# A change to a kernel

A Trainium2 kernel in Tile for eight cores. Each change is traced through the code before it is run; then its result is given, and at the end why.

## The inputs

From the reference program:

~~~python
kernel_name = 'mk_seq_preln_d1_jaxref_r8_322291'
~~~

The reference program's inputs, by name, type and shape, before any split over the cores:

~~~text
L0_attn_x: bfloat16 [16, 512, 128]
L0_attn_Wq: bfloat16 [128, 128]
L0_attn_bq: bfloat16 [128]
L0_attn_Wk: bfloat16 [128, 128]
L0_attn_bk: bfloat16 [128]
L0_attn_Wv: bfloat16 [128, 128]
L0_attn_bv: bfloat16 [128]
L0_attn_Wo: bfloat16 [128, 128]
L0_attn_bo: bfloat16 [128]
L0_attn_relative_k: bfloat16 [255, 8]
L0_attn_relative_v: bfloat16 [255, 8]
L0_ffn_router_w: bfloat16 [128, 8]
L0_ffn_router_b: bfloat16 [8]
L0_ffn_w1: bfloat16 [8, 128, 256]
L0_ffn_b1: bfloat16 [8, 256]
L0_ffn_w2: bfloat16 [8, 256, 128]
L0_ffn_b2: bfloat16 [8, 128]
L0_ffn_sw1: bfloat16 [2, 128, 256]
L0_ffn_sb1: bfloat16 [2, 256]
L0_ffn_sw2: bfloat16 [2, 256, 128]
L0_ffn_sb2: bfloat16 [2, 128]
~~~

## The kernel

This version passes the check below.

~~~python
import math
import concourse.bass as bass
from concourse import mybir
from concourse.masks import make_identity
BF = mybir.dt.bfloat16
F32 = mybir.dt.float32
ACT = mybir.ActivationFunctionType
ALU = mybir.AluOpType
AX = mybir.AxisListType
ENG = mybir.EngineType
OFF = 505
UW = 1024
KW = 890
SCALE = 1.0 / math.sqrt(8.0)
def input_shard_spec():
    return {"L0_attn_x": ("core_a", None, None)}
def lstat(li):
    return 8 * (li // 2) + li % 2
def kernel(tc, ins, outs):
    nc = tc.nc
    PE, DVE, SC, PL, SP = nc.tensor, nc.vector, nc.scalar, nc.gpsimd, nc.sync
    out = outs[0]
    x = ins["L0_attn_x"]
    pid = nc.partition_id()
    q = pid % 4
    from contextlib import ExitStack
    es = ExitStack()
    with es:
        cst = es.enter_context(tc.sbuf_pool(name="cst", bufs=1))
        dram = es.enter_context(tc.tile_pool(name="dram", bufs=1, space=bass.MemoryType.DRAM))
        apool = es.enter_context(tc.sbuf_pool(name="apool", bufs=8))
        fes = ExitStack()
        fr = fes.enter_context(tc.sbuf_pool(name="fr", bufs=1))
        es.enter_context(tc.manual_schedule(engines={ENG.PE, ENG.Activation, ENG.DVE, ENG.Pool}))
        def mm(o, l, r, start, stop=True):
            return PE.matmul(o, l, r, start=start, stop=stop, skip_group_check=True)
        rk, rv = ins["L0_attn_relative_k"], ins["L0_attn_relative_v"]
        xt = fr.tile([128, 4, 8, 128], BF, name="xt")
        xv = x.rearrange("b (c p) d -> c p b d", p=128)
        wnat = fr.tile([128, 4, 128], BF, name="wnat")
        brow = cst.tile([1, 128], BF, name="brow")
        rkn = fr.tile([128, 2, 8], BF, name="rkn")
        def row(n):
            return ins[n].rearrange("(o d) -> o d", o=1)
        SP.dma_start(out=xt[:, 0], in_=xv[0])
        SC.dma_start(out=rkn[:, 0, :], in_=rk[0:128, :])
        SC.dma_start(out=rkn[0:127, 1, :], in_=rk[128:255, :])
        SP.dma_start(out=wnat[:, 0, :], in_=ins["L0_attn_Wk"][:, :])
        SP.dma_start(out=wnat[:, 1, :], in_=ins["L0_attn_Wq"][:, :])
        SP.dma_start(out=brow[0:1, :], in_=row("L0_attn_bq"))
        for c in range(1, 4):
            SP.dma_start(out=xt[:, c], in_=xv[c])
        SP.dma_start(out=wnat[:, 2, :], in_=ins["L0_attn_Wv"][:, :])
        SP.dma_start(out=wnat[:, 3, :], in_=ins["L0_attn_Wo"][:, :])
        QL = cst.tile([128, 3, 8, 8, 8, 4], BF, name="QL")
        ones = cst.tile([128, 8], BF, name="ones")
        DVE.memset(ones[:], 1.0)
        warm = cst.tile([128, 8], F32, name="warm")
        SC.activation(warm[:], ones[:], ACT.Exp)
        neghalf = cst.tile([128, 8], F32, name="neghalf")
        DVE.memset(neghalf[:], -0.5)
        euler = cst.tile([128, 8], F32, name="euler")
        DVE.memset(euler[:], math.e)
        ident = cst.tile([128, 128], BF, name="ident")
        make_identity(nc, ident[:])
        for c in range(2):
            DVE.memset(QL[:, c].rearrange("p l k b i -> p (l k b i)"), 0.0)
        extv = dram.tile([1024, 9], BF, name="extv")
        PL.dma_start(out=extv[0:129, 0:8], in_=rv[0:1, :].broadcast_to([129, 8]))
        PL.dma_start(out=extv[129:384, 0:8], in_=rv[:, :])
        PL.dma_start(out=extv[384:639, 0:8], in_=rv[:, :])
        PL.dma_start(out=extv[639:1024, 0:8], in_=rv[254:255, :].broadcast_to([385, 8]))
        PL.dma_start(out=extv[:, 8:9].rearrange("(p s) o -> p s o", p=128), in_=ones[:].unsqueeze(2))
        wbase = 6 - 2 * q
        maskh = cst.tile([128, 8], F32, name="maskh")
        DVE.tensor_reduce(maskh[:], ident[:].rearrange("p (f k d) -> p k f d", f=2, k=8), AX.XY, ALU.add)
        maskg = cst.tile([128, 4], F32, name="maskg")
        DVE.tensor_reduce(maskg[:], ident[:].rearrange("p (j g d) -> p g j d", j=4, g=4), AX.XY, ALU.add)
        selb = cst.tile([128, 8, 128], BF, name="selb")
        def build_selb():
            idv = ident[:].rearrange("p (f b k) -> p b f k", f=2, b=8)
            for b in range(8):
                PL.tensor_copy(selb[:, b, :].rearrange("p (m d) -> p m d", d=8).rearrange("p (f k) d -> p f k d", f=2),
                               idv[:, b].unsqueeze(3).broadcast_to([128, 2, 8, 8]))
        psS = es.enter_context(tc.psum_pool(name="psS", bufs=3))
        psA = es.enter_context(tc.psum_pool(name="psA", bufs=1))
        def ps2(dt=F32, n=1024):
            return psS.tile([128, n], dt, name="S")
        flip = [0]
        def ps1(dt=F32):
            flip[0] ^= 1
            return psA.tile([128, 512 if dt is F32 else 1024], dt, name="av" if flip[0] else "ar")
        wT = cst.tile([128, 4, 128], BF, name="wT")
        wc = fr.tile([128, 3, 128], BF, name="wc")
        wnm = fr.tile([128, 3], F32, name="wnm")
        wj = fr.tile([128, 128], BF, name="wj")
        bcol = cst.tile([128, 2], F32, name="bcol")
        xn = fr.tile([128, 4, 8, 128], BF, name="xn")
        xnT = fr.tile([128, 4, 1024], BF, name="xnT")
        KT = cst.tile([128, 4, 8, 128], BF, name="KT")
        KT2 = cst.tile([128, 2, 8, 128], BF, name="KT2")
        V = cst.tile([128, 4, 8, 128], BF, name="V")
        xnTo = fr.tile([128, 4, 8, 16, 2], BF, name="xnTo")
        Qall = fr.tile([128, 4, 8, 32], BF, name="Qall")
        Qli = fr.tile([128, 3, 8, 8, 4], BF, name="Qli")
        Qd = dram.tile([3, 128, 256], BF, name="Qd")
        Qx = cst.tile([128, 8, 8, 128], BF, name="Qx")
        stt = fr.tile([128, 4, 8, 6], F32, name="stt")
        rstd1 = fr.tile([128, 4, 8], F32, name="rstd1")
        var1 = fr.tile([128, 4, 8], F32, name="var1")
        def center(i):
            SC.activation(wj[:], wnat[:, i, :], ACT.Copy, scale=-1.0 / 128, accum_out=wnm[:, i:i + 1])
            SC.activation(wc[:, i, :], wnat[:, i, :], ACT.Identity, bias=wnm[:, i:i + 1])
        def bn(c, lo, hi):
            for i in range(lo, hi):
                DVE.bn_stats(stt[:, c, i, :], xt[:, c, i, :])
        def variance(pool, st, v, n, shape):
            d = pool.tile([128, *shape], F32, name=n + "d")
            sv = pool.tile([128, *shape], F32, name=n + "s")
            at = [slice(None)] * (1 + len(shape))
            DVE.tensor_tensor(d[:], st[(*at, 1)], st[(*at, 4)], ALU.subtract)
            DVE.scalar_tensor_tensor(sv[:], st[(*at, 2)], 128e-5, st[(*at, 5)], ALU.add, ALU.add)
            DVE.scalar_tensor_tensor(d[:], d[:], 0.25, d[:], ALU.mult, ALU.mult)
            DVE.scalar_tensor_tensor(v, sv[:], 1.0 / 128, d[:], ALU.mult, ALU.add)
        def chunk_var(c):
            variance(fr, stt[:, c], var1[:, c], f"a{c}", [8])
        def chunk_rstd(c):
            PL.tensor_tensor(rstd1[:, c], var1[:, c], neghalf[:], ALU.pow)
        def scale_x(eng, c, lo, hi):
            if eng is SC:
                for i in range(lo, hi):
                    SC.activation(xn[:, c, i, :], xt[:, c, i, :], ACT.Copy, scale=rstd1[:, c, i:i + 1])
            else:
                eng.tensor_tensor(xn[:, c, lo:hi, :], xt[:, c, lo:hi, :], rstd1[:, c, lo:hi].unsqueeze(2).broadcast_to([128, hi - lo, 128]), ALU.mult)
        def trans(c, hf, ev):
            p = ps1(BF)
            for i in range(4):
                PE.transpose(p[:, 128 * i:128 * i + 128], xn[:, c, 4 * hf + i, :], ident[:])
            ev(xnT[:, c, 512 * hf:512 * hf + 512], p[:, 0:512])
        def own(c):
            DVE.tensor_copy(xnTo[:, c].unsqueeze(3), xnT[:, c].rearrange("p (b i q e) -> p b i q e", b=8, i=16, q=4)[:, :, :, bass.ds(q, 1), :])
        def qproj(c):
            p = ps1()
            mm(p[:, 0:256], wT[:, 1, :], xnTo[:, c].rearrange("p b i e -> p (b i e)"), True)
            DVE.tensor_scalar(Qall[:, c].rearrange("p b l -> p (b l)"), p[:, 0:256], bcol[:, 0:1], None, ALU.add)
        def kproj(c, hf, ev):
            p = ps1()
            mm(p[:, 0:512], wT[:, 0, :], xnT[:, c, 512 * hf:512 * hf + 512], True)
            ev(KT[:, c, 4 * hf:4 * hf + 4, :].rearrange("p b r -> p (b r)"), p[:, 0:512])
        def kt2(c):
            DVE.tensor_scalar(KT2[:, c - 2].rearrange("p b r -> p (b r)"), KT[:, c].rearrange("p b r -> p (b r)"), bcol[:, 1:2], None, ALU.add)
        def qx(eng, c, lo, hi):
            for k in range(lo, hi):
                if eng is SC:
                    SC.activation(Qx[:, k, :, 32 * c:32 * c + 32], Qall[:, c], ACT.Copy, scale=maskh[:, k:k + 1])
                else:
                    eng.tensor_scalar(Qx[:, k, :, 32 * c:32 * c + 32], Qall[:, c], maskh[:, k:k + 1], None, ALU.mult)
        def rowpos(l):
            return 16 * (l // 2) + 8 * (1 - l % 2)
        def ql(c):
            PL.tensor_copy(Qli[:, c - 1], Qall[:, c].rearrange("p b (i l) -> p l b i", l=8))
            SP.dma_start(out=Qd[c - 1], in_=Qli[:, c - 1].rearrange("p l b i -> p (l b i)"))
            qv = Qd[c - 1].rearrange("(f k d) (l m) -> f l d k m", f=2, k=8, l=8)
            for l in range(8):
                for f in range(2):
                    SP.dma_start(out=QL[64 * f + rowpos(l):64 * f + rowpos(l) + 8, c - 1, l].rearrange("p k b i -> p k (b i)"), in_=qv[f, l])
        def chunk_v(c, hf):
            p = ps1()
            for i in range(4):
                mm(p[:, 128 * i:128 * i + 128], xnT[:, c, 512 * hf + 128 * i:512 * hf + 128 * i + 128], wT[:, 2, :], i == 0)
            DVE.tensor_tensor(V[:, c, 4 * hf:4 * hf + 4, :], p[:, 0:512].rearrange("p (t d) -> p t d", d=128),
                              bvb[:].unsqueeze(1).broadcast_to([128, 4, 128]), ALU.add)
        RkW = fr.tile([128, 1024], BF, name="RkW")
        RkT = cst.tile([128, 1024], BF, name="RkT")
        RkS = cst.tile([128, 1024], BF, name="RkS")
        extkr = fr.tile([128, 2, 16, 8], BF, name="extkr")
        kd = dram.tile([8, 1024], BF, name="kd")
        DVE.tensor_copy(extkr[:, 0], rkn[:, 0, :].unsqueeze(1).broadcast_to([128, 16, 8]))
        DVE.tensor_copy(extkr[0:127, 1], rkn[0:127, 1, :].unsqueeze(1).broadcast_to([127, 16, 8]))
        cp = DVE.tensor_copy
        prk = ps1(BF)
        PE.transpose(prk[:, 0:128], extkr[:, 0].rearrange("p h d -> p (h d)"), ident[:])
        PE.transpose(prk[:, 128:255], extkr[0:127, 1].rearrange("p h d -> p (h d)"), ident[0:127, 0:127])
        center(0)
        center(1)
        bn(0, 0, 8)
        chunk_var(0)
        chunk_rstd(0)
        DVE.tensor_copy(RkW[:, 384:639], prk[:, 0:255])
        PL.tensor_copy(RkW[:, 129:384], RkW[:, 384:639])
        PL.tensor_copy(RkW[:, 0:129], RkW[:, 384:385].broadcast_to([128, 129]))
        PL.tensor_copy(RkW[:, 639:1024], RkW[:, 638:639].broadcast_to([128, 385]))
        pw = ps1(BF)
        for i in range(2):
            PE.transpose(pw[:, 128 * i:128 * i + 128], wc[:, i, :], ident[:])
        PE.transpose(pw[:, 256:257], brow[:], ident[0:1, 0:1])
        DVE.tensor_scalar(wT[:, 0, :], pw[:, 0:128], SCALE, None, ALU.mult)
        DVE.tensor_copy(wT[:, 1, :], pw[:, 128:256])
        DVE.tensor_copy(bcol[:, 0:1], pw[:, 256:257])
        bn(1, 0, 6)
        scale_x(DVE, 0, 0, 6)
        scale_x(SC, 0, 6, 8)
        DVE.tensor_copy(bcol[:, 1:2], RkW[:, 638:639])
        trans(0, 0, cp)
        trans(0, 1, SC.copy)
        bn(1, 6, 8)
        chunk_var(1)
        chunk_rstd(1)
        DVE.tensor_copy(RkT[:, 0:1018], RkW[:, bass.ds(wbase, 1018)])
        own(0)
        bn(2, 0, 2)
        qproj(0)
        kproj(0, 0, SC.copy)
        kproj(0, 1, SC.copy)
        qx(DVE, 0, 0, 6)
        qx(SC, 0, 6, 8)
        PL.memset(QL[:, 2].rearrange("p l k b i -> p (l k b i)"), 0.0)
        SP.dma_start(out=kd[:, :], in_=RkW[0:8, :])
        for lh in range(4):
            ksrc = kd[:, bass.ds(wbase + (24 - 8 * lh), 993)]
            for f in range(2):
                SP.dma_start(out=RkS[64 * f + 16 * lh:64 * f + 16 * lh + 16, 25:1017],
                             in_=bass.AP(ksrc.tensor, ksrc.offset, [[1, 2], [1024, 8], [1, 992]]))
        bvb = cst.tile([128, 128], BF, name="bvb")
        SP.dma_start(out=bvb[:], in_=row("L0_attn_bv").broadcast_to([128, 128]))
        RV = cst.tile([128, KW, 9], BF, name="RV")
        vsrc = extv[bass.ds(wbase, KW + 127), :]
        SP.dma_start(out=RV[:].rearrange("p k d -> p (k d)"), in_=bass.AP(vsrc.tensor, vsrc.offset, [[9, 128], [1, KW * 9]]))
        def late_loads():
            bob = cst.tile([128, 128], BF, name="bob")
            SP.dma_start(out=bob[:], in_=row("L0_attn_bo").broadcast_to([128, 128]))
            xo = fr.tile([128, 4, 256], BF, name="xo")
            xov = x.rearrange("b (lb i q e) d -> lb b i q (e d)", lb=4, q=4, e=2)
            for lb in range(4):
                SP.dma_start(out=xo[:, lb, :].rearrange("p (o f) -> p o f", o=1), in_=xov[lb][:, :, bass.ds(q, 1), :])
            return bob, xo
        w1 = cst.tile([128, 10, 256], BF, name="w1")
        w2 = cst.tile([128, 10, 2, 128], BF, name="w2")
        rw = cst.tile([128, 8], BF, name="rw")
        rbb = cst.tile([128, 8], BF, name="rbb")
        b1n = cst.tile([20, 128], BF, name="b1n")
        b2n = cst.tile([10, 128], BF, name="b2n")
        def ffn_loads():
            SP.dma_start(out=w1[:, 0:2, :], in_=ins["L0_ffn_sw1"].rearrange("e d h -> d e h"))
            SP.dma_start(out=w2[:, 0:2], in_=ins["L0_ffn_sw2"].rearrange("e (c h) d -> h e c d", c=2))
            SP.dma_start(out=w1[:, 2:10, :], in_=ins["L0_ffn_w1"].rearrange("e d h -> d e h"))
            SP.dma_start(out=w2[:, 2:10], in_=ins["L0_ffn_w2"].rearrange("e (c h) d -> h e c d", c=2))
            SP.dma_start(out=rw[:], in_=ins["L0_ffn_router_w"][:, :])
            SP.dma_start(out=rbb[:], in_=row("L0_ffn_router_b").broadcast_to([128, 8]))
            SP.dma_start(out=b1n[0:4, :], in_=ins["L0_ffn_sb1"].rearrange("e (c h) -> (e c) h", c=2))
            SP.dma_start(out=b1n[4:20, :], in_=ins["L0_ffn_b1"].rearrange("e (c h) -> (e c) h", c=2))
            SP.dma_start(out=b2n[0:8, :], in_=ins["L0_ffn_b2"][:, :])
            SP.dma_start(out=b2n[8:10, :], in_=ins["L0_ffn_sb2"][:, :])
        xres = cst.tile([128, 4, 2, 128], F32, name="xres")
        ocs = [cst.tile([128, 8, 32], F32, name=f"oc{i}") for i in range(2)]
        ocn = cst.tile([128, 4, 2, 8, 16], BF, name="ocn")
        R = cst.tile([128, 128], F32, name="R")
        Rb = cst.tile([128, 128], BF, name="Rb")
        orel = cst.tile([128, 8, 32], BF, name="orel")
        OT = cst.tile([32, 8, 2, 8, 8], BF, name="OT")
        Ats = {}
        AVt = {}
        def pair(lb, c, s):
            if (lb, c) not in Ats:
                At = apool.tile([128, 32, 128], BF, name="At")
                Ats[(lb, c)] = At
            A = Ats[(lb, c)]
            lh, bq = s // 2, s % 2
            skip = 128 * c - (128 * lb + 64 * lh + 63) >= 127
            li0 = 32 * lb + 16 * lh
            S = psS.tile([128, 2, 512], F32, name="S")
            Sv = S[:].rearrange("p f (l b k) -> p f b l k", l=16, b=4)
            for b4 in range(4):
                b = 4 * bq + b4
                for f in range(2):
                    lo = 64 * f
                    kk = (KT2[lo:lo + 64, c - 2, b, :] if skip else KT[lo:lo + 64, c, b, :])
                    mm(Sv[:, f, b4], kk, Qx[lo:lo + 64, :, b, li0:li0 + 16].rearrange("p k l -> p l k"), b4 == 0)
            if not skip and lb == 0:
                for l in range(16):
                    u0 = 128 * c - lstat(li0 + l) + OFF
                    for f in range(2):
                        lo = 64 * f
                        mm(S[:, f, 32 * l:32 * l + 32], RkT[lo:lo + 64, u0:u0 + 128],
                           Qx[lo:lo + 64, :, 4 * bq:4 * bq + 4, li0 + l].rearrange("p k b -> p b k"), False)
            elif not skip:
                for g in range(2):
                    I = li0 // 8 + g
                    u0 = 128 * c - 32 * I + OFF
                    for f in range(2):
                        lo = 64 * f
                        mm(S[:, f, 256 * g:256 * g + 256], RkS[lo:lo + 64, u0:u0 + 128],
                           QL[lo:lo + 64, I // 4 - 1, :, :, 4 * bq:4 * bq + 4, I % 4].rearrange("p l k b -> p l b k"), False)
            SC.activation(A[:, 16 * lh:16 * lh + 16, :].rearrange("p l (f b m) -> p f l b m", f=2, b=2)[:, :, :, bq, :],
                          S[:].rearrange("p f (l m) -> p f l m", l=16), ACT.Exp)
        def av_part(lb, bq, c, alt=False):
            if c == 0:
                AVt[bq] = psS.tile([128, 4, 32, 4], F32, name="S") if alt else psA.tile([128, 4, 32, 4], F32, name="av")
            av = AVt[bq]
            A = Ats[(lb, c)][:].rearrange("p l (f b k) -> p f b l k", f=2, b=8)
            for b4 in range(4):
                b = 4 * bq + b4
                for j in range(4):
                    mm(av[32 * j:32 * j + 32, b4], V[:, c, b, 32 * j:32 * j + 32],
                       A[:, j // 2, b, :, 4 * (j % 2):4 * (j % 2) + 4], b4 == 0 and c == 0)
            if c == 3:
                o = ocs[lb % 2][:, 4 * bq:4 * bq + 4, :]
                DVE.tensor_scalar(o, av[:, :, :, 0], maskg[:, 0:1], None, ALU.mult)
                for g in range(1, 4):
                    DVE.scalar_tensor_tensor(o, av[:, :, :, g], maskg[:, g:g + 1], o, ALU.mult, ALU.add)
        def ar_part(lb, c, h):
            if c == 0 and h == 0:
                AVt["ar"] = psA.tile([128, 32, 9], F32, name="ar")
            ar = AVt["ar"]
            for l in range(16 * h, 16 * h + 16):
                kk = 128 * c - lstat(32 * lb + l) + OFF
                mm(ar[:, l, :], Ats[(lb, c)][:, l, :], RV[:, kk, :], l == 0 and c == 0)
            if c == 3 and h == 1:
                sl = slice(32 * lb, 32 * lb + 32)
                DVE.reciprocal(R[:, sl], ar[:, :, 8])
                DVE.tensor_tensor(orel[:].rearrange("p d l -> p l d"), ar[:, :, 0:8],
                                  R[:, sl].unsqueeze(2).broadcast_to([128, 32, 8]), ALU.mult)
                DVE.tensor_copy(Rb[:, sl], R[:, sl])
        def t1_part(lb, alt=False):
            t1 = (psS.tile([128, 2048], BF, name="S")[0:32, 0:1024].rearrange("p (d f b k) -> p d f b k", d=8, f=2, b=8) if alt
                  else psA.tile([32, 8, 2, 8, 8], BF, name="ar"))
            for d in range(8):
                PE.transpose(t1[:, d].rearrange("p f b k -> p (f b k)"), orel[:, d, :], ident[:])
            for f in range(2):
                DVE.tensor_copy(OT[:, :, f].rearrange("p b k d -> p d b k"), t1[:, :, f])
        def t2_part(lb, alt=False):
            sl = slice(32 * lb, 32 * lb + 32)
            oc = ocs[lb % 2]
            t2 = psS.tile([128, 1024], F32, name="S") if alt else psA.tile([128, 512], F32, name="ar")
            rel = t2[:, 256:384].bitcast(BF)
            for b in range(8):
                mm(t2[:, 32 * b:32 * b + 32], selb[:, b, :], Rb[:, sl], b == 0)
            for b in range(8):
                PE.transpose(rel[:, 32 * b:32 * b + 32], OT[:, b].rearrange("p f k d -> p (f k d)"), ident[0:32, 0:32])
            DVE.tensor_tensor(oc[:], oc[:], t2[:, 0:256].rearrange("p (b l) -> p b l", b=8), ALU.mult)
            DVE.tensor_tensor(ocn[:, lb].rearrange("p e b i -> p b i e"), oc[:].rearrange("p b (i e) -> p b i e", e=2),
                              rel.rearrange("p (b i e) -> p b i e", b=8, e=2), ALU.add)
        def vproj(c):
            chunk_v(c, 0)
            chunk_v(c, 1)
        def wv2():
            p = ps1(BF)
            PE.transpose(p[:, 0:128], wc[:, 2, :], ident[:])
            PE.transpose(p[:, 128:256], wnat[:, 3, :], ident[:])
            DVE.tensor_copy(wT[:, 2:4, :].rearrange("p a b -> p (a b)"), p[:, 0:256])
        hold = {}
        def xo_load():
            hold["bob"], hold["xo"] = late_loads()
        def residual():
            PL.tensor_tensor(xres[:], hold["xo"][:].rearrange("p b (e d) -> p b e d", e=2),
                             hold["bob"][:].unsqueeze(1).unsqueeze(1).broadcast_to([128, 4, 2, 128]), ALU.add)
            PL.tensor_scalar(w2[:, 0:2], w2[:, 0:2], 0.5, None, ALU.mult)
        def norm_x(c):
            scale_x(DVE, c, 0, 6)
            scale_x(PL, c, 6, 8)
        b1T = cst.tile([128, 20], F32, name="b1T")
        def bias1():
            p = ps1(BF)
            PE.transpose(p[:, 0:20], b1n[:], ident[0:20, 0:20])
            DVE.tensor_copy(b1T[:], p[:, 0:20])
        L = {}
        def open_late():
            fes.close()
            lt = es.enter_context(tc.sbuf_pool(name="lt", bufs=1, reuse_waits="tile"))
            L["hpool"] = es.enter_context(tc.sbuf_pool(name="hpool", bufs=6, reuse_waits="tile"))
            for n, sh, dt in (("x1", [4, 2, 128], F32), ("xn2", [8, 128], BF), ("xn2T", [8, 128], BF), ("comb", [8, 8], F32), ("combb", [8, 8], BF),
                              ("st2", [8, 6], F32), ("v2", [8], F32), ("m2", [8], F32), ("g", [8, 8], F32), ("m8", [8, 8], F32), ("sel", [8, 8], F32),
                              ("pr", [2, 8], F32), ("dif", [8], F32), ("vd", [8], F32), ("vs", [8], F32)):
                L[n] = lt.tile([128, *sh], dt, name=n)
            L["cT"] = lt.tile([10, 1024], BF, name="cT")
            PL.memset(L["cT"][:], 0.5)
            L["osb"] = [lt.tile([128, 2, 2, 128], BF, name=f"osb{i}") for i in range(2)]
            L["every"] = [lt.tile([128, 8, 512], BF, name=f"every{i}") for i in range(2)]
        def post1(lb):
            x1, st2, v2, m2, d, sv = L["x1"], L["st2"], L["v2"], L["m2"], L["vd"], L["vs"]
            p = ps2()
            for e in range(2):
                mm(p[:, 128 * e:128 * e + 128], ocn[:, lb, e].rearrange("p b i -> p (b i)"), wT[:, 3, :], e == 0)
            DVE.tensor_tensor(x1[:, lb], p[:, 0:256].rearrange("p (e d) -> p e d", e=2), xres[:, lb], ALU.add)
            t = slice(2 * lb, 2 * lb + 2)
            for e in range(2):
                DVE.bn_stats(st2[:, 2 * lb + e, :], x1[:, lb, e, :])
            DVE.tensor_tensor(d[:, t], st2[:, t, 1], st2[:, t, 4], ALU.subtract)
            DVE.scalar_tensor_tensor(sv[:, t], st2[:, t, 2], 128e-5, st2[:, t, 5], ALU.add, ALU.add)
            DVE.scalar_tensor_tensor(d[:, t], d[:, t], 0.25, d[:, t], ALU.mult, ALU.mult)
            DVE.scalar_tensor_tensor(v2[:, t], sv[:, t], 1.0 / 128, d[:, t], ALU.mult, ALU.add)
            PL.tensor_tensor(v2[:, t], v2[:, t], neghalf[:, 0:2], ALU.pow)
            DVE.tensor_tensor(m2[:, t], st2[:, t, 1], st2[:, t, 4], ALU.add)
            DVE.tensor_scalar_mul(m2[:, t], m2[:, t], 0.5)
        def post2(lb):
            x1, xn2, xn2T, v2, m2 = L["x1"], L["xn2"], L["xn2T"], L["v2"], L["m2"]
            for e in range(2):
                i = 2 * lb + e
                DVE.tensor_scalar(xn2[:, i, :], x1[:, lb, e, :], m2[:, i:i + 1], v2[:, i:i + 1], ALU.subtract, ALU.mult)
            p = ps2(BF, 2048)
            for e in range(2):
                PE.transpose(p[:, 128 * e:128 * e + 128], xn2[:, 2 * lb + e, :], ident[:])
            DVE.tensor_copy(xn2T[:, 2 * lb:2 * lb + 2, :].rearrange("p t d -> p (t d)"), p[:, 0:256])
        def post3(lb):
            g, m8, dif = L["g"], L["m8"], L["dif"]
            t = slice(2 * lb, 2 * lb + 2)
            p = ps2()
            for e in range(2):
                mm(p[:, 8 * e:8 * e + 8], L["xn2T"][:, 2 * lb + e, :], rw[:], e == 0)
            DVE.tensor_tensor(g[:, t], p[:, 0:16].rearrange("p (t e) -> p t e", t=2), rbb[:].unsqueeze(1).broadcast_to([128, 2, 8]), ALU.add)
            for e in range(2):
                DVE.max(m8[:, 2 * lb + e, :], g[:, 2 * lb + e, :])
            DVE.tensor_tensor(dif[:, t], m8[:, t, 1], m8[:, t, 0], ALU.subtract)
            PL.tensor_tensor(dif[:, t], euler[:, 0:2], dif[:, t], ALU.pow)
        def post4(lb):
            g, m8, dif, pr, sel, comb, combb = L["g"], L["m8"], L["dif"], L["pr"], L["sel"], L["comb"], L["combb"]
            t = slice(2 * lb, 2 * lb + 2)
            bc = [128, 2, 8]
            DVE.tensor_scalar(pr[:, 0, t], dif[:, t], 1.0, None, ALU.add)
            DVE.tensor_tensor(sel[:, t], g[:, t], m8[:, t, 0:1].broadcast_to(bc), ALU.is_ge)
            DVE.reciprocal(pr[:, 0, t], pr[:, 0, t])
            DVE.tensor_tensor(comb[:, t], g[:, t], m8[:, t, 1:2].broadcast_to(bc), ALU.is_ge)
            DVE.tensor_tensor(pr[:, 1, t], pr[:, 0, t], dif[:, t], ALU.mult)
            DVE.tensor_tensor(pr[:, 0, t], pr[:, 0, t], pr[:, 1, t], ALU.subtract)
            DVE.tensor_tensor(comb[:, t], comb[:, t], pr[:, 1, t].unsqueeze(2).broadcast_to(bc), ALU.mult)
            DVE.tensor_tensor(sel[:, t], sel[:, t], pr[:, 0, t].unsqueeze(2).broadcast_to(bc), ALU.mult)
            DVE.tensor_tensor(comb[:, t], comb[:, t], sel[:, t], ALU.add)
            DVE.tensor_copy(combb[:, t], comb[:, t])
            p = ps2(BF, 2048)
            for e in range(2):
                PE.transpose(p[0:8, 128 * e:128 * e + 128], combb[:, 2 * lb + e, :], ident[:])
            DVE.tensor_copy(L["cT"][0:8, 256 * lb:256 * lb + 256], p[0:8, 0:256])
        hs = {}
        def ffn_h(hf, e):
            p = psS.tile([128, 2, 512], F32, name="S")
            h = L["hpool"].tile([128, 2, 512], BF, name="h")
            for c in range(2):
                mm(p[:, c, :], w1[:, e, 128 * c:128 * c + 128], L["xn2T"][:, 4 * hf:4 * hf + 4, :].rearrange("p t d -> p (t d)"), True)
            for c in range(2):
                SC.activation(h[:, c, :], p[:, c, :], ACT.Gelu, bias=b1T[:, 2 * e + c:2 * e + c + 1])
            hs[(hf, e)] = h
        ys = {}
        def ffn_y(hf, e):
            h = hs.pop((hf, e))
            x1, comb = L["x1"], L["comb"]
            if e != 1:
                ys[0] = psA.tile([128, 512], F32, name="av" if e % 2 == 0 else "ar")
            y = ys[0]
            for t in range(4):
                for c in range(2):
                    mm(y[:, 128 * t:128 * t + 128], h[:, c, 128 * t:128 * t + 128], w2[:, e, c, :], t == 0 and c == 0 and e != 1)
                if e == 1:
                    tt = 4 * hf + t
                    mm(y[:, 128 * t:128 * t + 128], L["cT"][:, 128 * tt:128 * tt + 128], b2n[:], False)
            a = x1[:, 2 * hf:2 * hf + 2]
            if e == 1:
                DVE.tensor_tensor(a, a, y[:].rearrange("p (b e d) -> p b e d", b=2, e=2), ALU.add)
            elif e > 1:
                for t in range(4):
                    ai = x1[:, 2 * hf + t // 2, t % 2, :]
                    o = ai if e < 9 else L["osb"][hf][:, t // 2, t % 2, :]
                    DVE.scalar_tensor_tensor(o, y[:, 128 * t:128 * t + 128], comb[:, 4 * hf + t, e - 2:e - 1], ai, ALU.mult, ALU.add)
        ov = out.rearrange("(h b) (hf lb i q e) d -> hf h lb b i q (e d)", h=2, hf=2, lb=2, q=4, e=2)
        def gather(hf):
            every, osb = L["every"][hf], L["osb"][hf]
            with tc.collective(replica_groups=[list(range(8))], shared_outs=[every[:]], sems=1) as cc:
                (recv,) = cc.sems
                cc.remote_dma_broadcast_einops(every[:], osb[:].rearrange("p b e d -> p (b e d)"), remote_sem=recv, repeat="R p f -> S p R f")
                cc.wait_inc(recv, 16, acquire=[every[:]])
            for h in range(2):
                for lb in range(2):
                    SP.dma_start(out=ov[hf, h, lb], in_=every[:, 4 * h:4 * h + 4, 256 * lb:256 * lb + 256])
        def av(lb, bq, *cs):
            for c in cs:
                av_part(lb, bq, c)
        def ar(lb, *us):
            for u in us:
                ar_part(lb, u // 2, u % 2)
        def P0(*ns):
            for n in ns:
                pair(0, n // 4, n % 4)
        P0(0, 1)
        norm_x(1)
        bn(2, 2, 6)
        P0(2)
        trans(1, 0, cp)
        trans(1, 1, cp)
        bn(2, 6, 8)
        chunk_var(2)
        chunk_rstd(2)
        kproj(1, 0, cp)
        kproj(1, 1, cp)
        P0(3, 4)
        own(1)
        bn(3, 0, 4)
        qproj(1)
        ql(1)
        norm_x(2)
        bn(3, 4, 8)
        P0(5)
        trans(2, 0, cp)
        trans(2, 1, cp)
        chunk_var(3)
        chunk_rstd(3)
        P0(6)
        kproj(2, 0, cp)
        kproj(2, 1, cp)
        kt2(2)
        own(2)
        P0(7)
        qproj(2)
        P0(8)
        norm_x(3)
        ql(2)
        P0(9)
        trans(3, 0, cp)
        trans(3, 1, cp)
        P0(10)
        kproj(3, 0, cp)
        kproj(3, 1, cp)
        kt2(3)
        center(2)
        own(3)
        P0(11)
        qproj(3)
        qx(DVE, 1, 0, 8)
        wv2()
        ql(3)
        P0(12)
        build_selb()
        vproj(0)
        P0(13)
        vproj(1)
        xo_load()
        ffn_loads()
        P0(14, 15)
        vproj(2)
        vproj(3)
        for c in (2, 3):
            qx(PL, c, 0, 8)
        residual()
        bias1()
        def P(lb, j):
            for n in (2 * j, 2 * j + 1):
                if lb < 3:
                    pair(lb, n // 4, n % 4)
                else:
                    pair(lb, (n % 8) // 2, 2 * (n % 2) + n // 8)
        P(1, 0)
        av(0, 0, 0, 1)
        P(1, 1)
        av(0, 0, 2, 3)
        P(1, 2)
        ar(0, 0, 1)
        P(1, 3)
        av(0, 1, 0, 1)
        P(1, 4)
        av(0, 1, 2, 3)
        P(1, 5)
        ar(0, 2, 3)
        P(1, 6)
        ar(0, 4, 5)
        P(1, 7)
        ar(0, 6, 7)
        open_late()
        P(2, 0)
        av(1, 0, 0, 1)
        t1_part(0)
        P(2, 1)
        av(1, 0, 2, 3)
        t2_part(0)
        P(2, 2)
        ar(1, 0, 1)
        post1(0)
        P(2, 3)
        av(1, 1, 0, 1)
        post2(0)
        P(2, 4)
        av(1, 1, 2, 3)
        post3(0)
        P(2, 5)
        ar(1, 2, 3)
        P(2, 6)
        ar(1, 4, 5)
        post4(0)
        P(2, 7)
        ar(1, 6, 7)
        P(3, 0)
        av(2, 0, 0, 1)
        t1_part(1)
        P(3, 1)
        av(2, 0, 2, 3)
        t2_part(1)
        P(3, 2)
        ar(2, 0, 1, 2)
        post1(1)
        P(3, 3)
        av(2, 1, 0, 1, 2, 3)
        ar(2, 3)
        post2(1)
        P(3, 4)
        ar(2, 4, 5, 6, 7)
        post3(1)
        P(3, 5)
        av(3, 0, 0, 1, 2, 3)
        t1_part(2, alt=True)
        P(3, 6)
        ar(3, 0, 1, 2, 3)
        post4(1)
        P(3, 7)
        t2_part(2, alt=True)
        ar(3, 4, 5)
        av(3, 1, 0, 1, 2)
        SC.activation(warm[:], ones[:], ACT.Gelu)
        ffn_h(0, 0)
        ffn_h(0, 1)
        ar(3, 6, 7)
        av(3, 1, 3)
        post1(2)
        ffn_h(0, 2)
        t1_part(3, alt=True)
        ffn_y(0, 0)
        ffn_y(0, 1)
        post2(2)
        ffn_h(0, 3)
        t2_part(3, alt=True)
        ffn_y(0, 2)
        post1(3)
        ffn_h(0, 4)
        post3(2)
        ffn_y(0, 3)
        post2(3)
        ffn_h(0, 5)
        post4(2)
        ffn_y(0, 4)
        post3(3)
        ffn_h(0, 6)
        ffn_y(0, 5)
        post4(3)
        seq = [(0, e) for e in range(6, 10)] + [(1, e) for e in range(10)]
        for a, b in zip(seq, seq[1:]):
            ffn_h(*b)
            ffn_y(*a)
            if a == (0, 9):
                gather(0)
        ffn_y(*seq[-1])
        gather(1)
~~~

## The check

Each version is built for the chip and then run in the instruction-level simulator with its race detector on. The run must end, and the outputs must be finite and agree with the reference within bounds. A version can fail by a data race, a semaphore race, a deadlock, NaN or inf, wrong values, a read of memory that it has not written, or a refusal by the build. The simulator fills memory that was never written with NaN and refuses most reads of bytes that still belong to an earlier tile. Tile gives a tile its slot at its first write; tiles of one tag take their slots in the order in which the code first writes them, while other ready work may be reordered; a deadlock over slots is found when the kernel is built.

## Change 1, to the kernel above

~~~diff
--- before.py
+++ after.py
@@ -42,7 +42,8 @@
         rkn = fr.tile([128, 2, 8], BF, name="rkn")
         def row(n):
             return ins[n].rearrange("(o d) -> o d", o=1)
-        SP.dma_start(out=xt[:, 0], in_=xv[0])
+        for hf in range(2):
+            SP.dma_start(out=xt[:, 0, 4 * hf:4 * hf + 4], in_=xv[0, :, 4 * hf:4 * hf + 4])
         SC.dma_start(out=rkn[:, 0, :], in_=rk[0:128, :])
         SC.dma_start(out=rkn[0:127, 1, :], in_=rk[128:255, :])
         SP.dma_start(out=wnat[:, 0, :], in_=ins["L0_attn_Wk"][:, :])
@@ -65,6 +66,11 @@
         make_identity(nc, ident[:])
         for c in range(2):
             DVE.memset(QL[:, c].rearrange("p l k b i -> p (l k b i)"), 0.0)
+        wbase = 6 - 2 * q
+        early = cst.tile([128, 4], BF, name="early")
+        ql0 = QL[:, 0].rearrange("p l k b i -> p (l k b i)")
+        DVE.tensor_copy(early[:, 0:1], ql0[:, bass.ds(wbase, 1)])
+        DVE.tensor_copy(early[:, 1:2], ql0[:, bass.ds(q, 1)])
         extv = dram.tile([1024, 9], BF, name="extv")
         PL.dma_start(out=extv[0:129, 0:8], in_=rv[0:1, :].broadcast_to([129, 8]))
         PL.dma_start(out=extv[129:384, 0:8], in_=rv[:, :])
@@ -122,10 +128,9 @@
             DVE.scalar_tensor_tensor(sv[:], st[(*at, 2)], 128e-5, st[(*at, 5)], ALU.add, ALU.add)
             DVE.scalar_tensor_tensor(d[:], d[:], 0.25, d[:], ALU.mult, ALU.mult)
             DVE.scalar_tensor_tensor(v, sv[:], 1.0 / 128, d[:], ALU.mult, ALU.add)
-        def chunk_var(c):
-            variance(fr, stt[:, c], var1[:, c], f"a{c}", [8])
-        def chunk_rstd(c):
-            PL.tensor_tensor(rstd1[:, c], var1[:, c], neghalf[:], ALU.pow)
+        def chunk_var(c, lo=0, hi=8):
+            variance(fr, stt[:, c, lo:hi], var1[:, c, lo:hi], f"a{c}{lo}", [hi - lo])
+            PL.tensor_tensor(rstd1[:, c, lo:hi], var1[:, c, lo:hi], neghalf[:, lo:hi], ALU.pow)
         def scale_x(eng, c, lo, hi):
             if eng is SC:
                 for i in range(lo, hi):
@@ -183,9 +188,10 @@
         PE.transpose(prk[:, 128:255], extkr[0:127, 1].rearrange("p h d -> p (h d)"), ident[0:127, 0:127])
         center(0)
         center(1)
-        bn(0, 0, 8)
-        chunk_var(0)
-        chunk_rstd(0)
+        bn(0, 0, 4)
+        chunk_var(0, 0, 4)
+        bn(0, 4, 8)
+        chunk_var(0, 4, 8)
         DVE.tensor_copy(RkW[:, 384:639], prk[:, 0:255])
         PL.tensor_copy(RkW[:, 129:384], RkW[:, 384:639])
         PL.tensor_copy(RkW[:, 0:129], RkW[:, 384:385].broadcast_to([128, 129]))
@@ -194,26 +200,25 @@
         for i in range(2):
             PE.transpose(pw[:, 128 * i:128 * i + 128], wc[:, i, :], ident[:])
         PE.transpose(pw[:, 256:257], brow[:], ident[0:1, 0:1])
+        scale_x(DVE, 0, 0, 4)
         DVE.tensor_scalar(wT[:, 0, :], pw[:, 0:128], SCALE, None, ALU.mult)
         DVE.tensor_copy(wT[:, 1, :], pw[:, 128:256])
         DVE.tensor_copy(bcol[:, 0:1], pw[:, 256:257])
-        bn(1, 0, 6)
-        scale_x(DVE, 0, 0, 6)
+        scale_x(DVE, 0, 4, 6)
         scale_x(SC, 0, 6, 8)
-        DVE.tensor_copy(bcol[:, 1:2], RkW[:, 638:639])
         trans(0, 0, cp)
         trans(0, 1, SC.copy)
-        bn(1, 6, 8)
+        bn(1, 0, 3)
+        DVE.tensor_copy(bcol[:, 1:2], RkW[:, 638:639])
+        own(0)
+        kproj(0, 0, SC.copy)
+        qproj(0)
+        DVE.tensor_copy(RkT[:, 0:1018], RkW[:, bass.ds(wbase, 1018)])
+        qx(DVE, 0, 0, 5)
+        qx(SC, 0, 5, 8)
+        kproj(0, 1, SC.copy)
+        bn(1, 3, 8)
         chunk_var(1)
-        chunk_rstd(1)
-        DVE.tensor_copy(RkT[:, 0:1018], RkW[:, bass.ds(wbase, 1018)])
-        own(0)
-        bn(2, 0, 2)
-        qproj(0)
-        kproj(0, 0, SC.copy)
-        kproj(0, 1, SC.copy)
-        qx(DVE, 0, 0, 6)
-        qx(SC, 0, 6, 8)
         PL.memset(QL[:, 2].rearrange("p l k b i -> p (l k b i)"), 0.0)
         SP.dma_start(out=kd[:, :], in_=RkW[0:8, :])
         for lh in range(4):
@@ -240,6 +245,10 @@
         rbb = cst.tile([128, 8], BF, name="rbb")
         b1n = cst.tile([20, 128], BF, name="b1n")
         b2n = cst.tile([10, 128], BF, name="b2n")
+        SP.dma_start(out=b1n[0:4, :], in_=ins["L0_ffn_sb1"].rearrange("e (c h) -> (e c) h", c=2))
+        SP.dma_start(out=b1n[4:20, :], in_=ins["L0_ffn_b1"].rearrange("e (c h) -> (e c) h", c=2))
+        SP.dma_start(out=b2n[0:8, :], in_=ins["L0_ffn_b2"][:, :])
+        SP.dma_start(out=b2n[8:10, :], in_=ins["L0_ffn_sb2"][:, :])
         def ffn_loads():
             SP.dma_start(out=w1[:, 0:2, :], in_=ins["L0_ffn_sw1"].rearrange("e d h -> d e h"))
             SP.dma_start(out=w2[:, 0:2], in_=ins["L0_ffn_sw2"].rearrange("e (c h) d -> h e c d", c=2))
@@ -247,10 +256,6 @@
             SP.dma_start(out=w2[:, 2:10], in_=ins["L0_ffn_w2"].rearrange("e (c h) d -> h e c d", c=2))
             SP.dma_start(out=rw[:], in_=ins["L0_ffn_router_w"][:, :])
             SP.dma_start(out=rbb[:], in_=row("L0_ffn_router_b").broadcast_to([128, 8]))
-            SP.dma_start(out=b1n[0:4, :], in_=ins["L0_ffn_sb1"].rearrange("e (c h) -> (e c) h", c=2))
-            SP.dma_start(out=b1n[4:20, :], in_=ins["L0_ffn_b1"].rearrange("e (c h) -> (e c) h", c=2))
-            SP.dma_start(out=b2n[0:8, :], in_=ins["L0_ffn_b2"][:, :])
-            SP.dma_start(out=b2n[8:10, :], in_=ins["L0_ffn_sb2"][:, :])
         xres = cst.tile([128, 4, 2, 128], F32, name="xres")
         ocs = [cst.tile([128, 8, 32], F32, name=f"oc{i}") for i in range(2)]
         ocn = cst.tile([128, 4, 2, 8, 16], BF, name="ocn")
@@ -367,7 +372,7 @@
         def open_late():
             fes.close()
             lt = es.enter_context(tc.sbuf_pool(name="lt", bufs=1, reuse_waits="tile"))
-            L["hpool"] = es.enter_context(tc.sbuf_pool(name="hpool", bufs=6, reuse_waits="tile"))
+            L["hpool"] = es.enter_context(tc.sbuf_pool(name="hpool", bufs=7, reuse_waits="tile"))
             for n, sh, dt in (("x1", [4, 2, 128], F32), ("xn2", [8, 128], BF), ("xn2T", [8, 128], BF), ("comb", [8, 8], F32), ("combb", [8, 8], BF),
                               ("st2", [8, 6], F32), ("v2", [8], F32), ("m2", [8], F32), ("g", [8, 8], F32), ("m8", [8, 8], F32), ("sel", [8, 8], F32),
                               ("pr", [2, 8], F32), ("dif", [8], F32), ("vd", [8], F32), ("vs", [8], F32)):
@@ -392,15 +397,16 @@
             PL.tensor_tensor(v2[:, t], v2[:, t], neghalf[:, 0:2], ALU.pow)
             DVE.tensor_tensor(m2[:, t], st2[:, t, 1], st2[:, t, 4], ALU.add)
             DVE.tensor_scalar_mul(m2[:, t], m2[:, t], 0.5)
-        def post2(lb):
-            x1, xn2, xn2T, v2, m2 = L["x1"], L["xn2"], L["xn2T"], L["v2"], L["m2"]
+        def post2d(lb):
+            x1, xn2, v2, m2 = L["x1"], L["xn2"], L["v2"], L["m2"]
             for e in range(2):
                 i = 2 * lb + e
                 DVE.tensor_scalar(xn2[:, i, :], x1[:, lb, e, :], m2[:, i:i + 1], v2[:, i:i + 1], ALU.subtract, ALU.mult)
+        def post2t(lb):
             p = ps2(BF, 2048)
             for e in range(2):
-                PE.transpose(p[:, 128 * e:128 * e + 128], xn2[:, 2 * lb + e, :], ident[:])
-            DVE.tensor_copy(xn2T[:, 2 * lb:2 * lb + 2, :].rearrange("p t d -> p (t d)"), p[:, 0:256])
+                PE.transpose(p[:, 128 * e:128 * e + 128], L["xn2"][:, 2 * lb + e, :], ident[:])
+            DVE.tensor_copy(L["xn2T"][:, 2 * lb:2 * lb + 2, :].rearrange("p t d -> p (t d)"), p[:, 0:256])
         def post3(lb):
             g, m8, dif = L["g"], L["m8"], L["dif"]
             t = slice(2 * lb, 2 * lb + 2)
@@ -412,7 +418,7 @@
                 DVE.max(m8[:, 2 * lb + e, :], g[:, 2 * lb + e, :])
             DVE.tensor_tensor(dif[:, t], m8[:, t, 1], m8[:, t, 0], ALU.subtract)
             PL.tensor_tensor(dif[:, t], euler[:, 0:2], dif[:, t], ALU.pow)
-        def post4(lb):
+        def post4d(lb):
             g, m8, dif, pr, sel, comb, combb = L["g"], L["m8"], L["dif"], L["pr"], L["sel"], L["comb"], L["combb"]
             t = slice(2 * lb, 2 * lb + 2)
             bc = [128, 2, 8]
@@ -426,9 +432,10 @@
             DVE.tensor_tensor(sel[:, t], sel[:, t], pr[:, 0, t].unsqueeze(2).broadcast_to(bc), ALU.mult)
             DVE.tensor_tensor(comb[:, t], comb[:, t], sel[:, t], ALU.add)
             DVE.tensor_copy(combb[:, t], comb[:, t])
+        def post4t(lb):
             p = ps2(BF, 2048)
             for e in range(2):
-                PE.transpose(p[0:8, 128 * e:128 * e + 128], combb[:, 2 * lb + e, :], ident[:])
+                PE.transpose(p[0:8, 128 * e:128 * e + 128], L["combb"][:, 2 * lb + e, :], ident[:])
             DVE.tensor_copy(L["cT"][0:8, 256 * lb:256 * lb + 256], p[0:8, 0:256])
         hs = {}
         def ffn_h(hf, e):
@@ -479,67 +486,65 @@
         def P0(*ns):
             for n in ns:
                 pair(0, n // 4, n % 4)
-        P0(0, 1)
+        bn(2, 0, 4)
+        P0(0)
         norm_x(1)
-        bn(2, 2, 6)
-        P0(2)
         trans(1, 0, cp)
         trans(1, 1, cp)
-        bn(2, 6, 8)
+        P0(1)
+        bn(2, 4, 8)
         chunk_var(2)
-        chunk_rstd(2)
         kproj(1, 0, cp)
+        P0(2)
         kproj(1, 1, cp)
-        P0(3, 4)
         own(1)
-        bn(3, 0, 4)
+        P0(3)
         qproj(1)
         ql(1)
+        bn(3, 0, 4)
         norm_x(2)
-        bn(3, 4, 8)
-        P0(5)
+        P0(4)
         trans(2, 0, cp)
         trans(2, 1, cp)
+        bn(3, 4, 8)
         chunk_var(3)
-        chunk_rstd(3)
+        P0(5)
+        kproj(2, 0, cp)
         P0(6)
-        kproj(2, 0, cp)
         kproj(2, 1, cp)
         kt2(2)
         own(2)
         P0(7)
-        qproj(2)
-        P0(8)
         norm_x(3)
-        ql(2)
-        P0(9)
         trans(3, 0, cp)
         trans(3, 1, cp)
-        P0(10)
+        P0(8)
+        qproj(2)
+        ql(2)
         kproj(3, 0, cp)
         kproj(3, 1, cp)
         kt2(3)
+        P0(9)
+        own(3)
         center(2)
-        own(3)
-        P0(11)
+        P0(10)
         qproj(3)
         qx(DVE, 1, 0, 8)
+        ql(3)
+        P0(11)
         wv2()
-        ql(3)
         P0(12)
         build_selb()
         vproj(0)
         P0(13)
-        vproj(1)
         xo_load()
         ffn_loads()
-        P0(14, 15)
-        vproj(2)
-        vproj(3)
+        P0(14)
+        vproj(1)
+        P0(15)
         for c in (2, 3):
             qx(PL, c, 0, 8)
         residual()
-        bias1()
         def P(lb, j):
             for n in (2 * j, 2 * j + 1):
                 if lb < 3:
@@ -547,6 +552,9 @@
                 else:
                     pair(lb, (n % 8) // 2, 2 * (n % 2) + n // 8)
         P(1, 0)
+        vproj(2)
+        vproj(3)
+        bias1()
         av(0, 0, 0, 1)
         P(1, 1)
         av(0, 0, 2, 3)
@@ -568,80 +576,100 @@
         t1_part(0)
         P(2, 1)
         av(1, 0, 2, 3)
+        P(2, 2)
         t2_part(0)
-        P(2, 2)
+        av(1, 1, 0, 1)
+        P(2, 3)
+        av(1, 1, 2, 3)
+        P(2, 4)
         ar(1, 0, 1)
         post1(0)
-        P(2, 3)
-        av(1, 1, 0, 1)
-        post2(0)
-        P(2, 4)
-        av(1, 1, 2, 3)
-        post3(0)
         P(2, 5)
         ar(1, 2, 3)
+        post2d(0)
         P(2, 6)
+        post2t(0)
         ar(1, 4, 5)
-        post4(0)
         P(2, 7)
+        post3(0)
         ar(1, 6, 7)
         P(3, 0)
         av(2, 0, 0, 1)
         t1_part(1)
+        post4d(0)
         P(3, 1)
+        t2_part(1)
         av(2, 0, 2, 3)
-        t2_part(1)
         P(3, 2)
-        ar(2, 0, 1, 2)
+        post4t(0)
+        av(2, 1, 0, 1)
+        ar(2, 0)
+        P(3, 3)
         post1(1)
-        P(3, 3)
-        av(2, 1, 0, 1, 2, 3)
-        ar(2, 3)
-        post2(1)
+        av(2, 1, 2, 3)
+        ar(2, 1, 2)
         P(3, 4)
-        ar(2, 4, 5, 6, 7)
+        ar(2, 3, 4, 5)
+        post2d(1)
+        P(3, 5)
+        post2t(1)
+        av(3, 0, 0, 1)
+        ar(2, 6, 7)
+        P(3, 6)
         post3(1)
-        P(3, 5)
-        av(3, 0, 0, 1, 2, 3)
+        av(3, 0, 2, 3)
+        ar(3, 0, 1)
+        P(3, 7)
         t1_part(2, alt=True)
-        P(3, 6)
-        ar(3, 0, 1, 2, 3)
-        post4(1)
-        P(3, 7)
-        t2_part(2, alt=True)
-        ar(3, 4, 5)
+        post4d(1)
+        ar(3, 2, 3, 4)
         av(3, 1, 0, 1, 2)
         SC.activation(warm[:], ones[:], ACT.Gelu)
         ffn_h(0, 0)
         ffn_h(0, 1)
-        ar(3, 6, 7)
+        ar(3, 5, 6, 7)
         av(3, 1, 3)
-        post1(2)
+        t2_part(2, alt=True)
         ffn_h(0, 2)
         t1_part(3, alt=True)
+        post4t(1)
+        post1(2)
+        ffn_h(0, 3)
         ffn_y(0, 0)
+        t2_part(3, alt=True)
+        ffn_h(0, 4)
+        post2d(2)
+        post1(3)
         ffn_y(0, 1)
-        post2(2)
-        ffn_h(0, 3)
-        t2_part(3, alt=True)
+        post2t(2)
+        ffn_h(0, 5)
+        post2d(3)
         ffn_y(0, 2)
-        post1(3)
-        ffn_h(0, 4)
         post3(2)
+        ffn_h(0, 6)
+        post2t(3)
         ffn_y(0, 3)
-        post2(3)
-        ffn_h(0, 5)
-        post4(2)
+        post4d(2)
+        post3(3)
+        ffn_h(0, 7)
         ffn_y(0, 4)
-        post3(3)
-        ffn_h(0, 6)
+        post4d(3)
+        ffn_h(0, 8)
+        post4t(2)
         ffn_y(0, 5)
-        post4(3)
-        seq = [(0, e) for e in range(6, 10)] + [(1, e) for e in range(10)]
-        for a, b in zip(seq, seq[1:]):
-            ffn_h(*b)
-            ffn_y(*a)
-            if a == (0, 9):
-                gather(0)
-        ffn_y(*seq[-1])
+        post4t(3)
+        ffn_h(0, 9)
+        ffn_y(0, 6)
+        ffn_h(1, 0)
+        ffn_y(0, 7)
+        ffn_h(1, 1)
+        ffn_y(0, 8)
+        ffn_h(1, 2)
+        ffn_y(0, 9)
+        gather(0)
+        ffn_h(1, 3)
+        for e in range(10):
+            ffn_y(1, e)
+            if e + 4 < 10:
+                ffn_h(1, e + 4)
         gather(1)
~~~

### Trace

1. Hunks, in order.
   - The `xt[:, 0]` load becomes two DMAs of four batches.
   - `wbase` is set earlier. A new `early` tile takes two one-column DVE reads of `QL[:, 0]` at register offsets.
   - `chunk_var(c, lo, hi)` absorbs `chunk_rstd`; scratch names become `a{c}{lo}`.
   - The chunk 0 prologue is split and reordered.
   - The `b1n`/`b2n` loads leave `ffn_loads`.
   - `hpool` goes from 6 to 7 buffers.
   - `post2` and `post4` split into `d` and `t` halves.
   - The P0 phase, the P(1..3) phases and the FFN tail are reordered. This touches tags `av`, `ar`, `S`, `At`, `h`, and buffers `orel`, `OT`, `ocs`, `cT`, `x1`.

2. Split load. `xv` is `c p b d`, so `xv[0, :, 4:8]` is [128, 4, 128], as is `xt[:, 0, 4:8]`. The two trips cover b 0-3 and 4-7, and the destinations do not overlap.

3. `early`. Does it read unwritten bytes? `DVE.memset(QL[:, c]...)` runs for c = 0, 1 on the line above, and the offsets are at most 6 and 3 inside 2048 columns. `early` has four columns, of which 0 and 1 are written and none is read. Source and destination are bf16 SBUF at partition 0, which is legal for a DVE copy. The later DMA write of `QL[:, 0]` in `ql(1)` is a tracked write-after-read.

4. `chunk_var(0, 0, 4)`. `stt[:, 0, 0:4]` is [128, 4, 6]; `at` has two slices, so `st[:, :, 1]` is [128, 4] and matches `d`. The names `a00`, `a04`, `a10`, `a20`, `a30` are distinct. `bn(0, 0, 4)` precedes the first call and `bn(0, 4, 8)` the second. The statistics of the other chunks cover 0-3 + 3-8 for chunk 1, and 0-4 + 4-8 for chunks 2 and 3, each ahead of its `chunk_var`. The Pool `pow` is now inside, so each `rstd1` precedes its `scale_x`.

5. Prologue order. `trans(0, 0)` needs `xn` 0-3, from `scale_x(DVE, 0, 0, 4)`. `trans(0, 1)` needs 4-7, from the DVE call (4, 5) and the SC call (6, 7). `own(0)` follows both, then `qproj(0)` with `bcol[:, 0:1]` already copied. `qx` covers k 0-4 on DVE and 5-7 on SC. `RkT` is written before `P0(0)`. `bcol[:, 1:2]` has its only reader in `kt2`, much later. The `ps1` tiles alternate tags, and each is evacuated within its helper; `prk` and `pw` are read before the next tile of their tag needs the slot.

6. P0 phase. Does any pair read K or Q early?
   - Pairs 0-3 use `KT` chunk 0.
   - `P0(4)` uses chunk 1, after both `kproj(1, ..)`.
   - `P0(8)` is c = 2. With lh = 0 the skip test is 256 - 63 = 193, and with lh = 1 it is 129, so `KT2[:, 0]` is read; `kt2(2)` precedes `P0(7)`.
   - `P0(12)` reads `KT2[:, 1]`, and `kt2(3)` precedes `P0(9)`.
   
   `qproj(2)` now sits after `P0(8)`, but lb 0 reads only `Qx` columns 0-31. `ql(1..3)` each follow their `qproj`.

7. Moved V work. `av(0, 0, 0, 1)` reads V 0 and 1; `vproj(1)` comes after `P0(14)`, and `vproj(2)`, `vproj(3)` after `P(1, 0)`, all ahead of it. They take `av`/`ar` through `ps1` when no accumulator is open. They read `xnT` from `fr`, which is closed later by `open_late()`. `bias1()` reads `b1n`, whose DMAs are now issued right after the tile is declared.

8. Could tag `ar` be requested while it is held? `t1_part(0)` comes after `ar(0, 6, 7)`; `t2_part(0)` precedes `ar(1, 0, 1)`. `t1_part(1)` and `t2_part(1)` lie between `ar(1, 6, 7)` and `ar(2, 0)`. The parts of lb 2 are 0; 1, 2; 3, 4, 5; 6, 7, and they finish before `ar(3, 0, 1)`. Those of lb 3 are 0, 1; 2, 3, 4; 5, 6, 7. During them `t1_part(2)` uses `alt=True`, tag `S`. Every unit occurs once, in order.

9. Tag `av`. (1,0) closes after `P(2, 1)`, then (1,1) opens; (2,0) closes after `P(3, 1)`, and (2,1) after `P(3, 3)`. (3,0) opens after `P(3, 5)` and closes with `av(3, 0, 2, 3)`; (3,1) closes with `av(3, 1, 3)`. `ffn_y(0, 0)` takes `av` after that. For lb 3, j = 0..3 gives c = j with s = 0, 2, so bq 0 is complete after `P(3, 3)`. `ar(3, 0, 1)` needs c = 0 with s = 1, 3, which is `P(3, 4)`. The reads at c = 3 follow `P(3, 7)`.

10. Single buffers. `orel` is read by `t1_part(2)` after `ar(2, 6, 7)` and before `ar(3, 7)`. `OT` from `t1_part(2)` is read by `t2_part(2)` before `t1_part(3)` overwrites it. `ocs[1]`: `t2_part(1)` precedes the `av(3, 0, .., 3)` write. `ocs[0]`: `t2_part(0)` precedes `av(2, 0, 2, 3)`, and `t2_part(2)` comes after `av(2, 1, 2, 3)`. The eight `At` slots: lb 2 reuses those of lb 0, drained by `ar(0, 6, 7)`; lb 3 reuses those of lb 1, drained by `ar(1, 6, 7)` before `P(3, 0)`.

11. Post stages. lb 0 runs post1, 2d, 2t, 3, 4d, 4t in order. lb 1's `post2t(1)` precedes `ffn_h(0, 0)`; `post4t(1)` precedes `ffn_y(0, 1)`, which reads `cT` columns 0-511. For lb 2 and 3, `post2t(2)` and `post2t(3)` precede `ffn_h(1, 0)`, and `post4t(3)` precedes `ffn_y(1, 1)`. The split halves take `xn2` and `combb` from `L`, the same tiles.

12. Tail and `h` slots. Does any `ffn_h` wait on a later `ffn_y`? Outstanding tiles: four after `ffn_h(0, 3)`, three after `ffn_y(0, 0)`, then four and three alternately; `ffn_h(1, 3)` makes four. The last loop adds e + 4 = 4..9 for e = 0..5. The peak is four of seven. The y tile opened by e = 0 stays in `ys[0]` until e = 1, and nothing takes `av` between. `S` tiles are consumed within each helper, three slots of two banks; with `av` and `ar` that is eight banks. `gather(0)` follows `ffn_y(0, 9)`, the last writer of `osb[0]`.

13. Space, in bytes per partition. `cst` is about 95,900 (`Qx` 16,384, `RV` 16,020, `QL` 12,288, `KT` and `V` 8,192 each, the rest smaller). `apool` is 65,536. `lt` is 30,240 and `hpool` 7 x 2,048 = 14,336. The total is about 206,000 against the usable space of about 208 KiB that the Trainium skill gives on its SBUF page, leaving some 6.6 KiB. With `fr` in place of the late pools the sum is near 200,000.

14. Weighing. No fault was found. The riskiest new access is the lb 3 accumulation running beside `t1_part(2)`; it is closed by `t1_part(2, alt=True)` standing before `ar(3, 5, 6, 7)`, which rewrites `orel`. The printed order is itself a valid serial order on each engine, with every slot's tile consumed before the slot's next use. The forecast is that the version passes.

Verdict before the run: it passes the check (chance of passing: 90 in 100).

### Result

The version passed the check.

## Why change 1 passed

A near version deadlocked:

~~~text
concourse.bass_interp.DeadlockException: Deadlock detected!
Tile av_1078 (needed by I-1079, InstMatmult from kernel.py::36) is waiting for a slot of tag 'av' (without tag= or offset=, a tile's tag is its name) of pool 'psA' (bufs=1); all of that tag's slots are held by av_1011.
If the tiles on a line above must be live at the same time, raise bufs= for their tag or give some of them another tag.
Core 0, ins I-1080, InstMatmult from kernel.py::36 deadlocked waiting for instruction I-1079, InstMatmult from kernel.py::36 to start in instruction I-1080
[cut]
~~~

From that version to this one:

~~~diff
--- before.py
+++ after.py
@@ -554,8 +554,8 @@
         P(1, 0)
         vproj(2)
+        vproj(3)
+        bias1()
         av(0, 0, 0, 1)
         P(1, 1)
-        vproj(3)
-        bias1()
         av(0, 0, 2, 3)
         P(1, 2)
~~~

The easiest place to break was the moved V work beside the first accumulator. `ps1` alternates the names `av` and `ar` in `psA`, which has `bufs=1`. `av(0, 0, 0, 1)` opens an `av` tile in `av_part`, and it is read out only under `if c == 3`, that is in `av(0, 0, 2, 3)`. Any `ps1` tile named `av` asked for between those calls must wait for matmuls that stand later on PE, whose order `manual_schedule` fixes.

The near version put `vproj(3)` and `bias1()` in that gap. `vproj(3)` takes two `ps1` tiles, so exactly one is an `av`. The message fits: `av_1078`, needed by an `InstMatmult`, waits for a slot held by `av_1011`. `av_1011` is the `av(0, 0, ...)` accumulator and `av_1078` the tile of `chunk_v(3, 1)`. Line 36 of the kernel is the `PE.matmul` call in `mm`, which `bias1` does not use. Counted from the start, the two tiles of `vproj(3)` are the 30th and 31st that `ps1` hands out, an `ar` and then an `av`, and the one of `bias1` is the 32nd, an `ar`.

Here `vproj(3)` and `bias1()` stand before `av(0, 0, 0, 1)`, so their tiles are read out first. The rule comes from the code (`bufs=1`, the `c == 3` readout, the fixed PE order) and from the message's wording about slots.

The trace in hindsight. The forecast was right. Step 7 decided it: "They take `av`/`ar` through `ps1` when no accumulator is open" is the condition the near version broke, though step 14 named the `t1_part(2)` region as the riskiest place.

Step 9 is false in "The reads at c = 3 follow `P(3, 7)`": `av(3, 0, 2, 3)` reads c = 3 before `P(3, 7)`. It is still safe, since for lb 3 `P(3, 3)` writes the bq 0 half of c = 3, the half that call reads.

The recounts of steps 12 and 13 hold: a peak of four `h` tiles of seven, and about 206,000 bytes of about 212,800. The pass settles the doubts about slot order and the `cT` and `orel` orders for the simulator; a chip run is not run.

To carry over. When work that takes tiles from a single-slot PSUM tag is moved, list the calls between an accumulator's first matmul and its readout, and check that none of them asks for the same tag, including through a helper that alternates tag names.
